# A change to a kernel

A Trainium2 kernel in Tile for eight cores. Each change is traced through the code before it is run; then its result is given, and at the end why.

## The inputs

From the reference program:

~~~python
kernel_name = 'mk_conv_preact_d1_conv_nhwc192_6e5b9d'
~~~

The reference program's inputs, by name, type and shape, before any split over the cores:

~~~text
x: bfloat16 [4, 256, 256, 192]
L0_conv_Wq: bfloat16 [192, 192]
L0_conv_bq: bfloat16 [192]
L0_conv_Wk: bfloat16 [192, 192]
L0_conv_bk: bfloat16 [192]
L0_conv_Wv: bfloat16 [192, 192]
L0_conv_bv: bfloat16 [192]
L0_conv_Wo: bfloat16 [192, 192]
L0_conv_bo: bfloat16 [192]
L0_conv_rel_table: bfloat16 [6, 15, 15]
~~~

## The kernel

This version passes the check below.

~~~python
import ml_dtypes
import numpy as np
from concourse import bass, mybir
from concourse.kernels.custom_comms.operand import get_peer_info
from concourse.libnrt import PhysicalAddress, logical_to_physical_core_id
BF = mybir.dt.bfloat16
F32 = mybir.dt.float32
ET = mybir.EngineType
ACTF = mybir.ActivationFunctionType
ALU = mybir.AluOpType
AX = mybir.AxisListType
NB = 4
LA = 13
XB = 17
GORD = (0, 1, 2, 3, 7, 4, 5, 6)
NG = 32
SCALE = 32.0 ** -0.5
def input_shard_spec():
    return {}
def rank_pa(arm, r):
    return PhysicalAddress.from_phys(logical_to_physical_core_id(arm.logical - arm.logical % 8 + r))
def row_parts(gr):
    if gr < 7:
        return [(32 * gr + 4, 0, 32)]
    return [(228, 0, 28), (0, 28, 4)]
def host_consts():
    bf = ml_dtypes.bfloat16
    c = {}
    p = np.arange(128)
    g = np.arange(32)
    vm = np.zeros((128, 96), np.float32)
    for h in range(3):
        vm[(p % 64) // 16 == h, h * 32:(h + 1) * 32] = 1
    km = np.concatenate([p[:, None] // 32 == np.arange(4)[None], p[:, None] % 64 // 32 == np.arange(2)[None]], 1).astype(np.float32)
    ga = np.zeros((128, 256), np.float32)
    ga[:32, 0:128] = p[None] // 6 == g[:, None]
    ga[:32, 128:256] = (128 + p[None] % 64) // 6 == g[:, None]
    c["f"] = np.concatenate([vm, km, p[:, None] % 32 == 0, ga], 1).astype(np.float32)
    col = np.arange(64)
    sel = np.zeros((128, 8, 64), np.float32)
    for w in range(8):
        sel[((col % 16) // 4) * 32 + w * 4 + col % 4, w, col] = 1
    t = np.arange(64)
    j, i = t // 8, t % 8
    kn = np.arange(16)
    j2, i2 = kn // 4, kn % 4
    mrow = ((i[:, None] < 4) != (i2[None] < 2)) * -1e30
    mcol = ((j[:, None] < 4) != (j2[None] < 2)) * -1e30
    mr = np.tile(mrow, (2, 6))
    mc = np.tile(mcol, (2, 6))
    mr[:64] = 0
    c["b"] = np.concatenate([np.eye(128), np.ones((128, 32)), mr, sel.reshape(128, 512)], 1).astype(bf)
    tab = np.zeros((8, 128, 96), np.float32)
    tab[7] = mc
    c["mcol"] = tab.astype(bf)
    return c
def kernel(tc, ins, outs):
    nc = tc.nc
    out = outs[0]
    x = ins["x"]
    W = {n: ins["L0_conv_W" + n] for n in "qkvo"}
    B = {n: ins["L0_conv_b" + n] for n in "qkvo"}
    rel = ins["L0_conv_rel_table"]
    hc = {k: nc.inline_tensor(v, name="c_" + k) for k, v in host_consts().items()}
    pid = nc.partition_id()
    is0 = pid == 0
    with (
        tc.sbuf_pool(name="const", bufs=1) as cp,
        tc.sbuf_pool(name="x", bufs=XB) as xp,
        tc.sbuf_pool(name="work", bufs=2) as wp,
        tc.psum_pool(name="gram", bufs=1) as gp,
        tc.psum_pool(name="ps", bufs=7) as sp,
    ):
        cb = cp.tile([128, 768], BF, name="cb")
        cf = cp.tile([128, 359], F32, name="cf")
        mcol = cp.tile([128, 96], BF, name="mcol")
        ident, ones, mrow, selw = cb[:, 0:128], cb[:, 128:160], cb[:, 160:256], cb[:, 256:768]
        vmask, kmask, sel4 = cf[:, 0:96], cf[:, 96:102], cf[:, 102:103]
        gTA, gTB = cf[0:32, 103:231], cf[0:32, 231:359]
        qTA = cp.tile([128, 16, 64], BF, name="qTA")
        qTB = cp.tile([128, 16, 32], BF, name="qTB")
        Kbd = cp.tile([128, 6, 256], BF, name="Kbd")
        Vbd = [cp.tile([128, 16, 96], BF, name=f"Vbd{i}") for i in range(2)]
        P = [cp.tile([128, 8, 2, 64], BF, name="P")] * 2
        aT = [cp.tile([97, 2, 1024], BF, name="aT")] * 2
        osb = [cp.tile([128, 1536], BF, name=f"osb{i}") for i in range(2)]
        land = [cp.tile([128, 7, 1536], BF, name=f"land{i}") for i in range(NB)]
        smine = [cp.tile([32, 2], F32, name=f"smine{i}") for i in range(4)]
        sall = [cp.tile([32, 8, 2], F32, name=f"sall{i}") for i in range(4)]
        xdB = [cp.tile([128, 2, 2, 64], BF, name=f"xdB{i}") for i in range(2)]
        half = cp.tile([32, 1], F32, name="half")
        nc.gpsimd.memset(half[:], -0.5)
        nc.gpsimd.memset(P[0][:, :, :, 48:64], 0.0)
        nc.gpsimd.memset(aT[0][96:97, 0], 1.0)
        for i in range(2):
            nc.gpsimd.memset(xdB[i][:], 0.0)
        xg = {}
        def load(G, eng, eng2=None, eng3=None):
            eng2, eng3 = eng2 or eng, eng3 or eng
            b, g = divmod(G, 8)
            t = xp.tile([128, 8, 192], BF, name="xg", tag="xg")
            xg[G] = t
            tf = t[:].rearrange("p j c -> p (j c)")
            c0 = pid * 32
            c1 = ((pid + 1) % 8) * 32
            parts = row_parts(GORD[g])
            if len(parts) == 1:
                r0 = parts[0][0]
                xr = x[b].rearrange("h w c -> (h w) c")[bass.ds(c0 + (r0 * 256 + 4), 32 * 256)].rearrange("(h w j) c -> h w j c", h=32, j=8)
                eng.dma_start(out=tf[:, 0:768], in_=xr[:, 0:4, 0:4, :].rearrange("h w j c -> w h (j c)"))
                eng2.dma_start(out=tf[0:96, 768:1536], in_=xr[:, 0:3, 4:8, :].rearrange("h w j c -> w h (j c)"))
                eng3.dma_start(out=tf[96:128, 768:1536], in_=x[b, r0:r0 + 32, bass.ds(c1, 4), :].rearrange("h j c -> h (j c)"))
                return
            for r0, lo, n in parts:
                xr = x[b, r0:r0 + n]
                for w in range(3):
                    (eng, eng2)[w % 2].dma_start(out=tf[w * 32 + lo:w * 32 + lo + n], in_=xr[:, bass.ds(c0 + 4 + 8 * w, 8), :].rearrange("h j c -> h (j c)"))
                eng3.dma_start(out=tf[96 + lo:96 + lo + n, 0:768], in_=xr[:, bass.ds(c0 + 28, 4), :].rearrange("h j c -> h (j c)"))
                eng3.dma_start(out=tf[96 + lo:96 + lo + n, 768:1536], in_=xr[:, bass.ds(c1, 4), :].rearrange("h j c -> h (j c)"))
        wA = cp.tile([128, 3, 192], BF, name="wA")
        wB = cp.tile([128, 3, 192], BF, name="wB")
        woA = cp.tile([97, 192], BF, name="woA")
        woB = cp.tile([96, 192], BF, name="woB")
        braw = cp.tile([128, 6], BF, name="braw")
        brev = cp.tile([64, 6, 16], BF, name="brev")
        nc.scalar.dma_start(out=cb[:], in_=hc["b"][:, :])
        for G in range(8):
            load(G, nc.sync, nc.scalar, nc.gpsimd)
        nc.gpsimd.dma_start(out=cf[:], in_=hc["f"][:, :])
        for k, n in enumerate("qkv"):
            nc.sync.dma_start(out=wA[:, k, :], in_=W[n][0:128, :])
            for u in range(2):
                nc.sync.dma_start(out=wB[u * 64:u * 64 + 64, k, :], in_=W[n][128:192, :])
        nc.vector.memset(braw[:], 0.0)
        for k, n in enumerate("qk"):
            nc.gpsimd.dma_start(out=braw[:, 2 * k:2 * k + 1], in_=B[n][0:128].rearrange("(p o) -> p o", o=1), allow_slow_non_contiguous=True)
            for u in range(2):
                nc.gpsimd.dma_start(out=braw[u * 64:u * 64 + 64, 2 * k + 1:2 * k + 2], in_=B[n][128:192].rearrange("(p o) -> p o", o=1),
                                    allow_slow_non_contiguous=True)
        nc.gpsimd.dma_start(out=braw[0:96, 4:6], in_=B["v"].rearrange("(c p) -> p c", p=96), allow_slow_non_contiguous=True)
        load(8, nc.sync)
        load(9, nc.sync)
        for h in range(6):
            for kk in range(2):
                nc.sync.dma_start(
                    out=brev[:, h, kk * 8:(kk + 1) * 8],
                    in_=bass.AP(rel[:].tensor, rel[:].offset + h * 225 + (kk + 6) * 15, [[1, 8], [15, 8], [1, 8]]),
                    allow_slow_non_contiguous=True)
        for G in range(10, XB):
            load(G, nc.sync)
        nc.gpsimd.dma_start(out=mcol[:], in_=hc["mcol"][bass.ds(pid, 1)].rearrange("o p f -> (o p) f"))
        nc.gpsimd.dma_start(out=woA[96:97, :], in_=B["o"].rearrange("(o d) -> o d", o=1))
        nc.gpsimd.dma_start(out=woA[0:96, :], in_=W["o"][0:96, :])
        nc.gpsimd.dma_start(out=woB[:], in_=W["o"][96:192, :])
        ball = cp.tile([128, 6], F32, name="ball")
        bias2 = cp.tile([128, 2, 2, 4, 96], BF, name="bias2")
        def late_consts():
            nc.vector.tensor_scalar(out=ball[:, 0:2], in0=braw[:, 0:2], scalar1=SCALE, scalar2=None, op0=ALU.mult)
            nc.vector.tensor_copy(out=ball[:, 2:6], in_=braw[:, 2:6])
        def bias_tiles():
            bias = wp.tile([64, 6, 16], BF, name="bias", tag="bias", bufs=1)
            for kn in range(16):
                j2, i2 = divmod(kn, 4)
                kr = 15 - (i2 * 4 + j2)
                nc.scalar.activation(out=bias[:, :, kn:kn + 1], in_=brev[:, :, kr:kr + 1], func=ACTF.Copy)
            bps = sp.tile([128, 512], F32, name="bps", tag="ps")
            for w2 in range(2):
                nc.tensor.matmul(out=bps[64 * w2:64 * w2 + 64, 0:96], lhsT=ident[0:64, 0:64],
                                 rhs=bias[:].rearrange("p h k -> p (h k)"), start=True, stop=True)
            nc.scalar.activation(out=bias2[:, 0].rearrange("p s a f -> p (s a) f"), in_=bps[:, 0:96].unsqueeze(1).to_broadcast([128, 8, 96]), func=ACTF.Copy)
            nc.gpsimd.tensor_tensor(out=bias2[:, 0, 1, 2:4, :], in0=bias2[:, 0, 1, 2:4, :], in1=mcol[:].unsqueeze(1).to_broadcast([128, 2, 96]), op=ALU.add)
        def wrap_bias():
            nc.gpsimd.tensor_copy(out=bias2[:, 1], in_=bias2[:, 0])
            rb = bias2[:, 1].rearrange("p s (a o) f -> p (s a) o f", o=2)[:, :, 1, :]
            nc.gpsimd.tensor_tensor(out=rb, in0=rb, in1=mrow.unsqueeze(1).to_broadcast([128, 4, 96]), op=ALU.add)
        gram, Wf, bvec, xT, xd = {}, {}, {}, {}, {}
        def bank(name):
            return sp.tile([128, 512], F32, name=name, tag="ps")
        def bankh(name):
            return sp.tile([128, 1024], BF, name=name, tag="ps")
        sqs, fold = {}, {}
        def squares(G, eng=None):
            sqs[G] = wp.tile([128, 1536], BF, name="sq", tag="sq")
            xf = xg[G][:].rearrange("p j c -> p (j c)")
            if eng == "act":
                nc.scalar.activation(out=sqs[G][:], in_=xf, func=ACTF.Square)
                return
            (eng or nc.gpsimd).tensor_tensor(out=sqs[G][:], in0=xf, in1=xf, op=ALU.mult)
        def sums(G):
            b, g = divmod(G, 8)
            if g == 0:
                gram[b] = gp.tile([128, 512], F32, name="gram", tag="gram")
            gm = gram[b]
            sq = sqs[G]
            xf = xg[G][:].rearrange("p j c -> p (j c)")
            for v, (t, c0) in enumerate(((xf, 0), (sq[:], 192))):
                for j in range(8):
                    q = j % 4
                    nc.tensor.matmul(out=gm[q * 32:q * 32 + 32, c0:c0 + 192], lhsT=ones, rhs=t[:, j * 192:(j + 1) * 192],
                                     start=(g == 0 and v == 0 and j < 4), stop=(g == 7 and v == 1 and j >= 4), skip_group_check=True)
        def stats_red(b):
            gm = gram[b]
            red = fold[b] = wp.tile([128, 2, 32], F32, name="red", tag="red")
            nc.vector.tensor_reduce(out=red[:].rearrange("p s g -> p (s g)"), in_=gm[:, 0:384].rearrange("p (g f) -> p g f", f=6),
                                    axis=AX.X, op=ALU.add)
        def stats_send(cc, b):
            red = fold[b]
            ps = bank("ps")
            for v in range(2):
                nc.tensor.matmul(out=ps[0:32, v:v + 1], lhsT=red[:, v, :], rhs=sel4,
                                 start=(v == 0), stop=(v == 1), skip_group_check=True)
            nc.vector.tensor_copy(out=smine[b][:], in_=ps[0:32, 0:2])
            cc.remote_dma_broadcast_einops(sall[b][:], smine[b][:], remote_sem=cc.sems[2 * NB + 1 + b], repeat="R p f -> S p R f")
            cc.wait_inc(cc.sems[2 * NB + 1 + b], 16, acquire=[sall[b][:]])
        def fold1(b):
            n = 6.0 * 65536.0
            mv = wp.tile([32, 2], F32, name="mv", tag="mv")
            nc.vector.tensor_reduce(out=mv[:], in_=sall[b][:].rearrange("p r f -> p f r"), axis=AX.X, op=ALU.add)
            rm = wp.tile([32, 2], F32, name="rm", tag="rm")
            msq = wp.tile([32, 1], F32, name="msq", tag="msq")
            nc.vector.tensor_scalar(out=rm[:, 1:2], in0=mv[:, 0:1], scalar1=-1.0 / n, scalar2=None, op0=ALU.mult)
            nc.vector.tensor_tensor(out=msq[:], in0=rm[:, 1:2], in1=rm[:, 1:2], op=ALU.mult)
            nc.vector.scalar_tensor_tensor(out=msq[:], in0=mv[:, 1:2], scalar=1.0 / n, in1=msq[:], op0=ALU.mult, op1=ALU.subtract)
            nc.vector.tensor_scalar(out=msq[:], in0=msq[:], scalar1=0.0, scalar2=1e-5, op0=ALU.max, op1=ALU.add)
            nc.gpsimd.tensor_tensor(out=rm[:, 0:1], in0=msq[:], in1=half[:], op=ALU.pow)
            fold[b] = rm
        def fold2(b):
            rm = fold[b]
            ps = bank("ps2")
            nc.tensor.matmul(out=ps[:, 0:2], lhsT=gTA, rhs=rm[:], start=True, stop=False, skip_group_check=True)
            nc.tensor.matmul(out=ps[:, 2:4], lhsT=gTB, rhs=rm[:], start=False, stop=True, skip_group_check=True)
            ch = wp.tile([128, 2, 2], F32, name="ch", tag="ch")
            nc.vector.tensor_copy(out=ch[:].rearrange("p k s -> p (k s)"), in_=ps[:, 0:4])
            wf = wp.tile([128, 2, 576], BF, name="wf", tag="wf")
            for k, w in enumerate((wA, wB)):
                nc.vector.tensor_scalar(out=wf[:, k, 0:192], in0=w[:, 0, :], scalar1=ch[:, k, 0:1], scalar2=SCALE, op0=ALU.mult, op1=ALU.mult)
                nc.vector.tensor_scalar(out=wf[:, k, 192:576], in0=w[:, 1:3, :].rearrange("p k d -> p (k d)"), scalar1=ch[:, k, 0:1],
                                        scalar2=None, op0=ALU.mult)
            hl = wp.tile([128, 2, 2], BF, name="hl", tag="hl")
            nc.vector.tensor_copy(out=hl[:, :, 0], in_=ch[:, :, 1])
            nc.vector.tensor_tensor(out=hl[:, :, 1], in0=ch[:, :, 1], in1=hl[:, :, 0], op=ALU.subtract)
            nc.vector.tensor_scalar(out=hl[:, 1, :], in0=hl[:, 1, :], scalar1=0.5, scalar2=None, op0=ALU.mult)
            fold[b] = wf, hl
        def fold3(b):
            wf, hl = fold[b]
            pb = bank("pb")
            jobs = [(0, 128, 0, 0)] + [(128, 192, 64 * u, 2) for u in range(2)] + [(192, 320, 0, 4)]
            jobs += [(320, 384, 64 * u, 6) for u in range(2)] + [(384, 480, 0, 8), (480, 576, 0, 10)]
            for n, (c0, c1, lo, o) in enumerate(jobs):
                for k in range(2):
                    nc.tensor.matmul(out=pb[lo:lo + c1 - c0, o:o + 2], lhsT=wf[:, k, c0:c1], rhs=hl[:, k, :],
                                     start=(n == 0 and k == 0), stop=(n == len(jobs) - 1 and k == 1), skip_group_check=True)
            bb = wp.tile([128, 6], F32, name="bb", tag="bb")
            bv = wp.tile([128, 6], F32, name="bv", tag="bv")
            nc.vector.tensor_reduce(out=bb[:, 0:4], in_=pb[:, 0:8].rearrange("p (m u) -> p m u", u=2), axis=AX.X, op=ALU.add)
            nc.vector.tensor_reduce(out=bb[0:96, 4:6], in_=pb[0:96, 8:12].rearrange("p (m u) -> p m u", u=2), axis=AX.X, op=ALU.add)
            nc.vector.tensor_tensor(out=bv[:, 0:4], in0=bb[:, 0:4], in1=ball[:, 0:4], op=ALU.add)
            nc.vector.tensor_tensor(out=bv[0:96, 4:6], in0=bb[0:96, 4:6], in1=ball[0:96, 4:6], op=ALU.add)
            Wf[b], bvec[b] = wf, bv
        def nrow(G):
            return 8
        xTB = {}
        def pool2(dst, src, nj, ni, wst):
            if ni == 8:
                v = src.rearrange("p j (g f u) -> p j g f u", g=2, u=2)
                nc.vector.tensor_tensor(out=dst.rearrange("p g (j f) -> p j g f", j=nj), in0=v[:, :, :, :, 0], in1=v[:, :, :, :, 1], op=ALU.max)
            else:
                v = src.rearrange("p j (h g w i u) -> p j h g w i u", h=2, g=2, w=8, u=2)
                d = dst.rearrange("p g (j w h i) -> p g j w h i", j=nj, w=8, h=2)
                for h in range(2):
                    for g in range(2):
                        nc.vector.tensor_tensor(out=d[:, g, :, :, h, :], in0=v[:, :, h, g, :, :, 0], in1=v[:, :, h, g, :, :, 1], op=ALU.max)
        def t_A(G):
            xT[G] = wp.tile([128, 1024], BF, name="xT", tag="xT")
            xd[G] = wp.tile([128, 2, 128], BF, name="xd", tag="xd")
            tp = bankh("tp")
            for j in range(8):
                nc.tensor.transpose(out=tp[:, j * 128:(j + 1) * 128], in_=xg[G][:, j, 0:128], identity=ident)
            nc.scalar.activation(out=xT[G][:], in_=tp[:], func=ACTF.Copy)
        def pool_A(G):
            m1 = wp.tile([128, 4, 128], BF, name="m1", tag="m1", bufs=1)
            v = xT[G][:].rearrange("p (j u f) -> p j u f", u=2, f=128)
            nc.vector.tensor_tensor(out=m1[:], in0=v[:, :, 0, :], in1=v[:, :, 1, :], op=ALU.max)
            pool2(xd[G][:], m1[:], 4, nrow(G), None)
        def t_B(G):
            xTB[G] = wp.tile([128, 512], BF, name="xTB", tag="xTB")
            tp = bankh("tpb")
            for j in range(4):
                for q in range(2):
                    nc.tensor.transpose(out=tp[64 * q:64 * q + 64, j * 128:(j + 1) * 128], in_=xg[G][:, q * 4 + j, 128:192], identity=ident)
            nc.scalar.activation(out=xTB[G][:], in_=tp[:, 0:512], func=ACTF.Copy)
        def pool_B(G):
            m1 = wp.tile([128, 2, 128], BF, name="m1b", tag="m1b")
            v = xTB[G][:].rearrange("p (j u f) -> p j u f", u=2, f=128)
            nc.vector.tensor_tensor(out=m1[:], in0=v[:, :, 0, :], in1=v[:, :, 1, :], op=ALU.max)
            for q in range(2):
                pool2(xdB[G % 2][64 * q:64 * q + 64, :, q, :], m1[64 * q:64 * q + 64], 2, nrow(G), None)
        qb = {}
        def q_main(G):
            wf, bv = Wf[G // 8], bvec[G // 8]
            qb = [bank("qp") for _ in range(2)]
            for h in range(2):
                nc.tensor.matmul(out=qb[h][:], lhsT=wf[:, 0, 0:128], rhs=xT[G][:, h * 512:(h + 1) * 512], start=True, stop=False, skip_group_check=True)
            for h in range(2):
                nc.tensor.matmul(out=qb[h][:], lhsT=wf[64 * h:64 * h + 64, 1, 0:128], rhs=xTB[G][64 * h:64 * h + 64, :],
                                 start=False, stop=True, skip_group_check=True)
            for h in range(2):
                nc.scalar.activation(out=qTA[:].rearrange("p w (a i) -> p a w i", i=8)[:, h * 4:(h + 1) * 4],
                                     in_=qb[h][:].rearrange("p (a w i) -> p a w i", w=16, i=8), func=ACTF.Identity, bias=bv[:, 0:1])
        def q_rest(G):
            wf, bv = Wf[G // 8], bvec[G // 8]
            qb = bank("qr")
            for h in range(2):
                nc.tensor.matmul(out=qb[64 * h:64 * h + 64, :], lhsT=wf[:, 0, 128:192], rhs=xT[G][:, h * 512:(h + 1) * 512],
                                 start=True, stop=False, skip_group_check=True)
            for h in range(2):
                nc.tensor.matmul(out=qb[64 * h:64 * h + 64, :], lhsT=wf[64 * h:64 * h + 64, 1, 128:192], rhs=xTB[G][64 * h:64 * h + 64, :],
                                 start=False, stop=True, skip_group_check=True)
            nc.scalar.activation(out=qTB[:].rearrange("p w (a i) -> p a w i", i=8),
                                 in_=qb[:].rearrange("p (a w i) -> p a w i", w=16, i=8), func=ACTF.Identity, bias=bv[:, 1:2])
        def keys(G):
            b, u = G // 8, G % 2
            wf, bv = Wf[b], bvec[b]
            kp = bank("kp")
            src = (xd[G][:].rearrange("p g k -> p (g k)"), xdB[u][:].rearrange("p g q k -> p (g q k)"))
            for k in range(2):
                nc.tensor.matmul(out=kp[:, 0:256], lhsT=wf[:, k, 192:320], rhs=src[k], start=(k == 0), stop=False, skip_group_check=True)
            for k in range(2):
                for h in range(2):
                    nc.tensor.matmul(out=kp[64 * h:64 * h + 64, 256:512], lhsT=wf[:, k, 320:384], rhs=src[k],
                                     start=False, stop=(k == 1), skip_group_check=True)
            kT = wp.tile([128, 2, 256], BF, name="kT", tag="kT", bufs=1)
            for c in range(2):
                nc.scalar.activation(out=kT[:, c, :], in_=kp[:, c * 256:(c + 1) * 256], func=ACTF.Identity, bias=bv[:, 2 + c:3 + c])
            kTs[G] = kT
        kTs = {}
        def kmasked(G):
            kT = kTs[G]
            for c, h0, h1 in ((0, 0, 4), (1, 4, 6)):
                nc.gpsimd.tensor_tensor(out=Kbd[:, h0:h1], in0=kT[:, c].unsqueeze(1).to_broadcast([128, h1 - h0, 256]),
                                        in1=kmask[:, h0:h1].unsqueeze(2).to_broadcast([128, h1 - h0, 256]), op=ALU.mult)
        vt = {}
        def vtok(G):
            b, u = G // 8, G % 2
            wf = Wf[b]
            vp = bank("vt")
            for g in range(2):
                for k in range(2):
                    nc.tensor.matmul(out=vp[:, g * 192:(g + 1) * 192],
                                     lhsT=xd[G][:, g, :] if k == 0 else xdB[u][:, g].rearrange("p q k -> p (q k)"),
                                     rhs=wf[:, k, 384:576], start=(g == 0 and k == 0), stop=(g == 1 and k == 1), skip_group_check=True)
            vt[G] = wp.tile([128, 2, 192], BF, name="vt", tag="vt", bufs=1)
            nc.scalar.activation(out=vt[G][:].rearrange("p g d -> p (g d)"), in_=vp[:, 0:384], func=ACTF.Copy)
        def vals(G, w4):
            u = G % 2
            vp = bank("vp")
            for w in range(4):
                g, w8 = divmod(w4 * 4 + w, 8)
                for c in range(2):
                    nc.tensor.matmul(out=vp[64 * c:64 * c + 64, w * 96:(w + 1) * 96], lhsT=selw[:, w8 * 64:(w8 + 1) * 64],
                                     rhs=vt[G][:, g, c * 96:(c + 1) * 96], start=(w == 0), stop=(w == 3), skip_group_check=True)
            vps[w4] = vp
        vps = {}
        def vmasked(G, w4):
            u = G % 2
            vp = vps[w4]
            nc.vector.tensor_tensor(out=Vbd[u][:, w4 * 4:w4 * 4 + 4, :], in0=vp[:, 0:384].rearrange("p (w d) -> p w d", d=96),
                                    in1=vmask.unsqueeze(1).to_broadcast([128, 4, 96]), op=ALU.mult)
        Ss = {}
        def kw(lo, hi, h0, h1, w):
            g, w8 = divmod(w, 8)
            return Kbd[lo:hi, h0:h1].rearrange("p h (g j w i) -> p h g j w i", g=2, j=4, w=8)[:, :, g, :, w8, :]
        def scores(G, s):
            g = G % 8
            u = G % 2
            S = Ss[G, s] = bank("S")
            for w2 in range(2):
                lo, hi = 64 * w2, 64 * w2 + 64
                nc.tensor.matmul(out=S[lo:hi, 0:384], lhsT=ident[:, lo:hi], rhs=bias2[:, int(GORD[g] == 7), s],
                                 start=True, stop=False, skip_group_check=True)
            for a in range(4):
                for w2 in range(2):
                    w = (s * 4 + a) * 2 + w2
                    nc.tensor.matmul(out=S[64 * w2:64 * w2 + 64, a * 96:a * 96 + 64], lhsT=qTA[:, w, :], rhs=kw(0, 128, 0, 4, w),
                                     start=False, stop=False, skip_group_check=True)
                for w2 in range(2):
                    w = (s * 4 + a) * 2 + w2
                    for h in range(2):
                        lo = 64 * w2 + 32 * h
                        nc.tensor.matmul(out=S[lo:lo + 32, a * 96 + 64:a * 96 + 96], lhsT=qTB[64 * h:64 * h + 64, w, :],
                                         rhs=kw(64 * h, 64 * h + 64, 4, 6, w), start=False, stop=(a == 3), skip_group_check=True)
        def smax(G, s):
            S = Ss[G, s]
            nm = wp.tile([128, 24], BF, name="nm", tag="nm")
            nc.vector.tensor_reduce(out=nm[:], in_=S[:, 0:384].rearrange("p (h k) -> p h k", k=16), axis=AX.X, op=ALU.max, negate=True)
            Ss[G, s, 1] = nm
        def expo(G, s):
            u = G % 2
            S, nm = Ss[G, s], Ss[G, s, 1]
            nc.tensor.matmul(out=S[:, 0:384], lhsT=ident, rhs=nm[:].unsqueeze(2).to_broadcast([128, 24, 16]),
                             start=False, stop=True, skip_group_check=True)
            nc.scalar.activation(out=P[u][:, s * 4:(s + 1) * 4, :, 0:48], in_=S[:, 0:384].rearrange("p (a c f) -> p a c f", a=4, c=2), func=ACTF.Exp)
        def norm(G, s):
            u = G % 2
            Ph = P[u][:, s * 4:(s + 1) * 4, :, 0:48].rearrange("p a c (h k) -> p (a c) h k", k=16)
            sm = wp.tile([128, 8, 3], F32, name="smt", tag="smt")
            nc.vector.tensor_reduce(out=sm[:], in_=Ph, axis=AX.X, op=ALU.add)
            rs = wp.tile([128, 8, 3], F32, name="rs", tag="rs")
            nc.vector.reciprocal(out=rs[:], in_=sm[:])
            Ss[G, s, 2] = rs
        def normalize(G, s):
            u = G % 2
            rs = Ss[G, s, 2]
            Ph = P[u][:, s * 4:(s + 1) * 4, :, 0:48].rearrange("p a c (h k) -> p (a c) h k", k=16)
            nc.gpsimd.tensor_tensor(out=Ph, in0=Ph, in1=rs[:].unsqueeze(3).to_broadcast([128, 8, 3, 16]), op=ALU.mult)
        PT = {}
        def ptrans(G):
            u = G % 2
            tp = bankh("ptp")
            for a in range(8):
                nc.tensor.transpose(out=tp[:, a * 128:(a + 1) * 128], in_=P[u][:, a].rearrange("p c f -> p (c f)"), identity=ident)
            PT[G] = tp
        def ptcopy(G):
            tp = PT[G]
            PT[G] = wp.tile([128, 8, 128], BF, name="PT", tag="PT", bufs=1)
            nc.vector.tensor_copy(out=PT[G][:].rearrange("p a f -> p (a f)"), in_=tp[:])
        def pv(G, s):
            b, u, ni = G // 8, G % 2, nrow(G)
            bv = bvec[b]
            ap = [bank("ap") for _ in range(2)]
            for wl in range(8):
                w = s * 8 + wl
                a, w2 = divmod(w, 2)
                for c in range(2):
                    nc.tensor.matmul(out=ap[c][0:96, wl * 64:(wl + 1) * 64], lhsT=Vbd[u][64 * c:64 * c + 64, w, :],
                                     rhs=PT[G][64 * c:64 * c + 64, a, 64 * w2:64 * w2 + 64], start=True, stop=True)
            for c in range(2):
                nc.scalar.activation(out=aT[u][0:96, c].rearrange("p (a w i) -> p a w i", w=16, i=ni)[:, :, s * 8:(s + 1) * 8, :],
                                     in_=ap[c][0:96, :].rearrange("p (w a i) -> p a w i", w=8, i=ni), func=ACTF.Identity, bias=bv[0:96, 4 + c:5 + c])
        def proj(G, jj):
            u = G % 2
            fp = bank("fp")
            for q in range(2):
                j = jj * 2 + q
                nc.tensor.matmul(out=fp[:, q * 192:(q + 1) * 192], lhsT=aT[u][0:97, 0, j * 128:(j + 1) * 128], rhs=woA[:],
                                 start=(q == 0), stop=False, skip_group_check=True)
                nc.tensor.matmul(out=fp[:, q * 192:(q + 1) * 192], lhsT=aT[u][0:96, 1, j * 128:(j + 1) * 128], rhs=woB,
                                 start=False, stop=(q == 1), skip_group_check=True)
            fps[jj] = fp
        fps = {}
        def resid(G, jj):
            u = G % 2
            fp = fps[jj]
            nc.vector.tensor_tensor(out=osb[u][:, jj * 384:(jj + 1) * 384], in0=fp[:, 0:384],
                                    in1=xg[G][:, jj * 2:jj * 2 + 2, :].rearrange("p j c -> p (j c)"), op=ALU.add)
        def send(cc, G):
            L = land[G % NB]
            recv, cdone = cc.sems[G % NB], cc.sems[2 * NB]
            for arm in tc.SwitchCoreId([ET.Pool], n=128):
                r = arm.logical % 8
                if r == 0:
                    cc.wait_entry_barrier(synchronizes=[])
                    if NB <= G + 1 < NG:
                        N = G + 1
                        if N > NB:
                            cc.wait_inc(cdone, 7, block_collective=True)
                        for rr in range(1, 8):
                            info = get_peer_info(arm.pa, rank_pa(arm, rr))
                            m = 1 << (info.peer_dma_mask.bit_length() - 1)
                            cc.remote_sem_update(cc.sems[NB + N % NB], pid=info.peer_pid, routing_id=info.peer_routing_id,
                                                 dma_engine_mask=m, release=[land[N % NB][:]], local_sem=cdone)
                    tot = sum(get_peer_info(rank_pa(arm, rr), arm.pa).peer_dma_mask.bit_count() for rr in range(1, 8))
                    cc.wait_inc(recv, tot, acquire=[L[:]])
                    if G == NG - 1:
                        cc.wait_inc(cdone, 7, block_collective=True)
                else:
                    info = get_peer_info(arm.pa, rank_pa(arm, 0))
                    if G >= NB:
                        cc.wait_inc(cc.sems[NB + G % NB], 1, block_collective=True)
                    cc.remote_dma(L[:, r - 1], osb[G % 2][:], remote_sem=recv, pid=info.peer_pid,
                                  routing_id=info.peer_routing_id, dma_engine_mask=info.peer_dma_mask)
        def stores(G):
            b, g = divmod(G, 8)
            L, S = land[G % NB], osb[G % 2]
            ro, wo, hr = 256 * 192, 1536, 32 * 192
            parts = row_parts(GORD[g])
            def st(row, col, dims, src):
                o = out[b, row]
                nc.sync.dma_start(out=bass.AP(o.tensor, o.offset + col * 192, dims), in_=src, cond=is0, cond_hint=False)
            for row, lo, n in parts:
                if len(parts) == 1:
                    st(row, 4, [[wo, 4], [ro, 32], [1, wo]], S[:])
                    for r in range(1, 7):
                        st(row, 32 * r + 4, [[wo, 4], [ro, 32], [1, wo]], L[:, r - 1])
                    st(row, 228, [[wo, 3], [ro, 32], [1, wo]], L[0:96, 6])
                else:
                    for w in range(4):
                        p0 = w * 32 + lo
                        nr = 7 if w < 3 else 6
                        st(row, 4 + 8 * w, [[ro, n], [1, wo]], S[p0:p0 + n])
                        st(row, 36 + 8 * w, [[ro, n], [hr, nr], [1, wo]], L[p0:p0 + n, 0:nr])
                st(row, 252, [[ro, n], [1, 768]], L[96 + lo:96 + lo + n, 6, 0:768])
                st(row, 0, [[ro, n], [1, 768]], L[96 + lo:96 + lo + n, 6, 768:1536])
        with tc.collective(replica_groups=[list(range(8))], shared_outs=[t[:] for t in land] + [t[:] for t in sall],
                           sems=2 * NB + 1 + 4) as cc:
            def on(f, G, *a):
                if 0 <= G < NG:
                    f(G, *a)
            def early(s):
                return [8 + 2 * (s + 2), 9 + 2 * (s + 2)] if s <= 0 else [s + LA]
            def step(s):
                S1, S2, S3 = s + 1, s + 2, s + 3
                fb, fr = divmod(s + LA - 8, 8)
                if not (0 < fb < 4):
                    fr = -1
                if s >= 1:
                    on(load, s + XB - 1, nc.sync)
                if s == -1:
                    bias_tiles()
                if s == 0:
                    wrap_bias()
                if fr == 0:
                    stats_red(fb)
                if fr == 2:
                    fold1(fb)
                if S3 >= 2:
                    on(t_A, S3)
                on(scores, S1, 0)
                on(smax, S1, 0)
                on(scores, S1, 1)
                on(smax, S1, 1)
                if fr == 0:
                    stats_send(cc, fb)
                on(ptrans, s)
                on(ptcopy, s)
                on(keys, S2)
                on(kmasked, S2)
                if fr == 2:
                    fold2(fb)
                if S3 >= 2:
                    on(pool_A, S3)
                on(q_main, S2)
                on(expo, S1, 0)
                on(expo, S1, 1)
                on(norm, S1, 0)
                on(normalize, S1, 0)
                on(pv, s, 0)
                on(vals, S1, 0)
                on(vmasked, S1, 0)
                on(vals, S1, 1)
                on(vmasked, S1, 1)
                for G in early(s):
                    on(sums, G)
                on(norm, S1, 1)
                on(normalize, S1, 1)
                for G in early(s + 1):
                    on(squares, G, ("act" if G % 2 else None) if s < 0 else None)
                on(pv, s, 1)
                on(vals, S1, 2)
                on(vmasked, S1, 2)
                on(vals, S1, 3)
                on(vmasked, S1, 3)
                if S3 >= 2:
                    on(t_B, S3)
                if fr == 2:
                    fold3(fb)
                on(q_rest, S2)
                on(vtok, S2)
                if S3 >= 2:
                    on(pool_B, S3)
                for jj in range(4):
                    on(proj, s, jj)
                    on(resid, s, jj)
            with tc.manual_schedule():
                for G in range(8):
                    squares(G, "act" if G % 2 else nc.vector)
                    sums(G)
                    if G in (3, 5):
                        g = (G - 3) // 2
                        t_B(g)
                        pool_B(g)
                        t_A(g)
                        pool_A(g)
                stats_red(0)
                stats_send(cc, 0)
                late_consts()
                fold1(0)
                fold2(0)
                fold3(0)
                squares(8)
                squares(9, "act")
                for s in range(-2, NG):
                    step(s)
                    if s >= 0:
                        send(cc, s)
                        if s >= 1:
                            stores(s - 1)
                stores(NG - 1)
~~~

## The check

Each version is built for the chip and then run in the instruction-level simulator with its race detector on. The run must end, and the outputs must be finite and agree with the reference within bounds. A version can fail by a data race, a semaphore race, a deadlock, NaN or inf, wrong values, a read of memory that it has not written, or a refusal by the build. The simulator fills memory that was never written with NaN and refuses most reads of bytes that still belong to an earlier tile. Tile gives a tile its slot at its first write; tiles of one tag take their slots in the order in which the code first writes them, while other ready work may be reordered; a deadlock over slots is found when the kernel is built. The race detector takes semaphore waits and drains, with what follows from them, as order. Queue order serves between TensorE's matmuls and transposes, except in the row-tile case below; on another engine it does not order a compute instruction's write after an earlier compute instruction's read, whatever the distance. It also counts as data races, when nothing orders them, two engines on one PSUM bank and 32-partition quadrant, reads included; two matmuls from different row tiles of one tiling mode into one bank and quadrant; and two Pool instructions in which different Q7 cores both read or both write the same 16 partitions, the cores being counted from each operand's start partition. A wait on an engine's compute instruction covers its earlier compute instructions. Most reads of SBUF or PSUM bytes last written under another tensor's name are refused, padding included.

## Change 1, to the kernel above

~~~diff
--- before.py
+++ after.py
@@ -78,7 +78,7 @@
         vmask, kmask, sel4 = cf[:, 0:96], cf[:, 96:102], cf[:, 102:103]
         gTA, gTB = cf[0:32, 103:231], cf[0:32, 231:359]
         qTA = cp.tile([128, 16, 64], BF, name="qTA")
-        qTB = cp.tile([128, 16, 32], BF, name="qTB")
+        qTB = cp.tile([128, 8, 64], BF, name="qTB")
         Kbd = cp.tile([128, 6, 256], BF, name="Kbd")
         Vbd = [cp.tile([128, 16, 96], BF, name=f"Vbd{i}") for i in range(2)]
         P = [cp.tile([128, 8, 2, 64], BF, name="P")] * 2
@@ -125,7 +125,7 @@
         brev = cp.tile([64, 6, 16], BF, name="brev")
         nc.scalar.dma_start(out=cb[:], in_=hc["b"][:, :])
         for G in range(8):
-            load(G, nc.sync, nc.scalar, nc.gpsimd)
+            load(G, nc.sync, nc.sync, nc.gpsimd)
         nc.gpsimd.dma_start(out=cf[:], in_=hc["f"][:, :])
         for k, n in enumerate("qkv"):
             nc.sync.dma_start(out=wA[:, k, :], in_=W[n][0:128, :])
@@ -310,14 +310,16 @@
         def q_rest(G):
             wf, bv = Wf[G // 8], bvec[G // 8]
             qb = bank("qr")
+            xa = xT[G][:].rearrange("p (j w u i) -> p u j w i", w=8, u=2, i=8)
+            xb = xTB[G][:].rearrange("p (j w u i) -> p u j w i", w=8, u=2, i=8)
             for h in range(2):
-                nc.tensor.matmul(out=qb[64 * h:64 * h + 64, :], lhsT=wf[:, 0, 128:192], rhs=xT[G][:, h * 512:(h + 1) * 512],
-                                 start=True, stop=False, skip_group_check=True)
-            for h in range(2):
-                nc.tensor.matmul(out=qb[64 * h:64 * h + 64, :], lhsT=wf[64 * h:64 * h + 64, 1, 128:192], rhs=xTB[G][64 * h:64 * h + 64, :],
-                                 start=False, stop=True, skip_group_check=True)
+                nc.tensor.matmul(out=qb[64 * h:64 * h + 64, :], lhsT=wf[:, 0, 128:192], rhs=xa[:, h], start=True, stop=False, skip_group_check=True)
+            for q in range(2):
+                for h in range(2):
+                    nc.tensor.matmul(out=qb[64 * h:64 * h + 64, q * 256:(q + 1) * 256], lhsT=wf[64 * q:64 * q + 64, 1, 128:192],
+                                     rhs=xb[64 * q:64 * q + 64, h], start=False, stop=(q == 1), skip_group_check=True)
             nc.scalar.activation(out=qTB[:].rearrange("p w (a i) -> p a w i", i=8),
-                                 in_=qb[:].rearrange("p (a w i) -> p a w i", w=16, i=8), func=ACTF.Identity, bias=bv[:, 1:2])
+                                 in_=qb[:].rearrange("p (a w i) -> p a w i", w=8, i=8), func=ACTF.Identity, bias=bv[:, 1:2])
         def keys(G):
             b, u = G // 8, G % 2
             wf, bv = Wf[b], bvec[b]
@@ -384,11 +386,9 @@
                     nc.tensor.matmul(out=S[64 * w2:64 * w2 + 64, a * 96:a * 96 + 64], lhsT=qTA[:, w, :], rhs=kw(0, 128, 0, 4, w),
                                      start=False, stop=False, skip_group_check=True)
                 for w2 in range(2):
-                    w = (s * 4 + a) * 2 + w2
-                    for h in range(2):
-                        lo = 64 * w2 + 32 * h
-                        nc.tensor.matmul(out=S[lo:lo + 32, a * 96 + 64:a * 96 + 96], lhsT=qTB[64 * h:64 * h + 64, w, :],
-                                         rhs=kw(64 * h, 64 * h + 64, 4, 6, w), start=False, stop=(a == 3), skip_group_check=True)
+                    lo, hi = 64 * w2, 64 * w2 + 64
+                    nc.tensor.matmul(out=S[lo:hi, a * 96 + 64:a * 96 + 96], lhsT=qTB[lo:hi, s * 4 + a, :],
+                                     rhs=kw(lo, hi, 4, 6, (s * 4 + a) * 2 + w2), start=False, stop=(a == 3), skip_group_check=True)
         def smax(G, s):
             S = Ss[G, s]
             nm = wp.tile([128, 24], BF, name="nm", tag="nm")
@@ -573,20 +573,25 @@
                     on(resid, s, jj)
             with tc.manual_schedule():
                 for G in range(8):
-                    squares(G, "act" if G % 2 else nc.vector)
+                    squares(G, nc.vector)
                     sums(G)
-                    if G in (3, 5):
-                        g = (G - 3) // 2
-                        t_B(g)
-                        pool_B(g)
-                        t_A(g)
-                        pool_A(g)
+                    if G == 3:
+                        t_B(0)
+                    if G == 5:
+                        t_A(0)
+                    if G == 6:
+                        pool_B(0)
+                        pool_A(0)
                 stats_red(0)
                 stats_send(cc, 0)
+                t_B(1)
+                t_A(1)
                 late_consts()
                 fold1(0)
                 fold2(0)
+                pool_B(1)
                 fold3(0)
+                pool_A(1)
                 squares(8)
                 squares(9, "act")
                 for s in range(-2, NG):
~~~

### Trace

1. The diff, hunk by hunk.
 - `qTB` goes from `[128, 16, 32]` to `[128, 8, 64]`: 512 bf16 per partition, 1024 bytes, both ways.
 - The first eight loads put their second part on `nc.sync` instead of `nc.scalar`.
 - `q_rest` takes the views `xa` and `xb`. It still issues two K=128 matmuls, then four K=64 matmuls in place of two, into one `ps` bank `qr`; the activation splits with w=8.
 - `scores` replaces the four per-`a` matmuls for heads 4 and 5 with two, into bank `S`.
 - The prologue puts squares of G 0..7 on `nc.vector`, and moves the t_A/t_B/pool_A/pool_B calls of groups 0 and 1 (tags `ps`, `xT`, `xTB`, `xd`, `m1`, `m1b`).

2. The `qTB` layout. Does the producer agree with the consumer? Previously partition half h held rows j=4h..4h+3 for all 16 windows. Now `xa = xT[G][:].rearrange("p (j w u i) -> p u j w i", w=8, u=2, i=8)` splits 1024 columns into 8x8x2x8, so window = 2w+u. Output half h receives windows of parity h, with columns (j, w, i) = 512. The activation reads `p (a w i)` with w=8, i=8, giving a=8, and writes `p w (a i)` with (a i)=64. Thus `qTB[64h + c, w, :]` holds all 64 queries of window 2w+h. In `scores`, `qTB[lo:hi, s * 4 + a, :]` at lo=64*w2 is window 2(4s+a)+w2, which is the argument given to `kw`. For s=1, a=3, w2=1 that is index 7, window 15, the last. The layout is consistent.

3. The keys in the new `scores` matmul. `kw(lo, hi, 4, 6, ...)` reads `Kbd` heads 4 and 5 on half w2. `keys` writes both halves of columns 256:512 from `wf[:, k, 320:384]`, and `kmask` columns 4:6 use `p % 64 // 32`, so both halves carry the same keys. Bias chunk `bv[:, 3]` is also filled on both halves. Output is 64 rows by 32 columns, 2x4x4 moving elements. Shapes and values close.

4. Does the new `scores` write one bank and quadrant from two row tiles? w2=0 uses rows 0..63 and writes partitions 0..63, quadrants 0 and 1. w2=1 uses rows 64..127 and writes quadrants 2 and 3. Across a=0..3 each quadrant sees only one 64-row tile. The other writers of `S` contract over 128 partitions, so they use the full row span. This closes on the partition numbers.

5. The data of `q_rest`. `t_B` places row q*4+j on half q, so `xb[64q:64q+64, h]` is 4x8x8=256 columns of rows 4q..4q+3. The output slice `q * 256:(q + 1) * 256` is exactly those rows in the (j, w, i) order. `wB` is loaded on both halves, so `wf[64q:64q+64, 1, 128:192]` is valid for both q. Three free dims on the moving side against a flat output is the form that `kw` already presents with 4x4x4 elements. The sums are arithmetically right: the K=128 matmul starts each half with `start=True`, and h=0 and h=1 lie in different quadrants, so neither clears the other's bits.

6. Which row tiles do the four K=64 matmuls of `q_rest` use, and where do they write?
 - q=0, h=0: operands at partitions 0..63, row tile 0; output partitions 0..63, quadrants 0 and 1, columns 0:256.
 - q=0, h=1: row tile 0; quadrants 2 and 3, columns 0:256.
 - q=1, h=0: row tile 64; quadrants 0 and 1, columns 256:512.
 - q=1, h=1: row tile 64; quadrants 2 and 3, columns 256:512.
 The bank is one, `qb = bank("qr")`, 512 fp32 = 2048 bytes. So the first and third matmul are 64-row, 64-column matmuls of one tiling mode, from different row tiles, into the same bank and quadrants 0 and 1. The second and fourth repeat this on quadrants 2 and 3.

7. Does anything order that pair? The columns are disjoint, so no element dependency joins them. Between them stands one TensorE matmul and no instruction of another engine on this bank; the ScalarE activation comes after all four. Both sit on TensorE, so at most queue order holds, and the check exempts row tiles from it. The Trainium skill's PSUM page says that different row tiles cannot access one PSUM bank at the same time, that software must synchronise them, and that such pairs were measured to raise a collision. Disjoint columns do not help, since the conflict is by bank and quadrant.

8. Did the replaced code have the same form? The old pair used row tile 64h with output half 64h, so row tile 0 met quadrants 0 and 1 and row tile 64 met quadrants 2 and 3. `q_main` gives each h its own bank, and `pv` uses `ap[c]` per row tile c. The new q loop is the first place where two row tiles cross one quadrant.

9. The prologue order. Could it deadlock or starve a slot? Each of `xT`, `xTB`, `xd` has two slots, written first by group 0 and then by group 1; `t_A(2)` comes only at step -1, after the group 0 readers of step -2. `m1` has one slot: `pool_A(0)` finishes it at G==6, before `pool_A(1)`. `sq` has two slots: `squares(G)` waits for `sums(G-2)`, already queued. In the tail TensorE has `t_B(1)`, `t_A(1)`, then the matmuls of fold2 and fold3; VectorE has fold1, fold2, `pool_B(1)`, fold3, `pool_A(1)`. ScalarE evacuates `tpb` and `tp` without needing the later VectorE work. No cycle appears.

10. Reads before writes in the prologue. `pool_A(0)` at G==6 reads `xT[0]` from `t_A(0)` at G==5; `pool_B(0)` reads `xTB[0]` from G==3; `keys(0)` at s=-2 follows both. `ball` is written by `late_consts` before fold3 reads it. The moved loads change only the issuing queue, and Tile puts their waits on the readers.

11. Weighing. Layout, values, slots and operands close in steps 2 to 5, 9 and 10. What remains is step 6: two row tiles of one mode into one bank and quadrant, unordered, in every `q_rest` call from G=0 on. It is fixed by the operand partitions on every schedule, not by timing. The forecast is a data race report on the `qr` bank.

Verdict before the run: it fails with a data race (chance of passing: 5 in 100).

### Result

The version failed with a data race.

~~~text
concourse.bass_interp.WorkerRaceCondition: Worker process crashed during simulation: 1 (exit code 1), 2 (exit code 1), 3 (exit code 1), 4 (exit code 1), 5 (exit code 1), 6 (exit code 1), 7 (exit code 1), 8 (exit code 1)
Worker 1 raised bass_rust.PsumBankConflict: PSUM bank conflict (core 0): PE WRITE(qr_600) and the earlier PE WRITE(qr_600) both use PSUM bank 3, partitions 0-31, and nothing orders them: the earlier instruction is PE instruction #446 and engine PE is only synchronized with PE instructions through #324. PSUM collision: two Tensor Engine matmuls from different row tiles (stationary operands at SBUF partitions 0 and 64, tiling mode 64x64) write the same PSUM bank quadrant (partitions 0-63 and 0-63) without ordering. The PE array runs different row tiles of one tiling mode concurrently; on trn2 th [cut]
Prior Instruction I-603 :  PE Matmult out=[dt.float32@qr_600_set:[[512, 64], [1, 256]]] in=[dt.bfloat16@xTB_351_set:[[512, 64], [16, 32], [1, 8]], dt.bfloat16@wf_500_set+704:[[1152, 64], [1, 64]]] start_tensor_calc=False stop_tensor_calc=False tile_size=(64, 64) tile_position=(0, 0) ldweights=False  layer=timed_kernel
Current Instruction I-605 :  PE Matmult out=[dt.float32@qr_600_set+256:[[512, 64], [1, 256]]] in=[dt.bfloat16@xTB_351_set+32768:[[512, 64], [16, 32], [1, 8]], dt.bfloat16@wf_500_set+74432:[[1152, 64], [1, 64]]] start_tensor_calc=False stop_tensor_calc=True tile_size=(64, 64) tile_position=(64, 0) ldweights=False  layer=timed_kernel
Prior Instruction Traceback:
File "kernel.py", line 598, in kernel
step(s)
File "kernel.py", line 567, in step
on(q_rest, S2)
File "kernel.py", line 508, in on
f(G, *a)
File "kernel.py", line 319, in q_rest
nc.tensor.matmul(out=qb[64 * h:64 * h + 64, q *
~~~

## Trying a fix

Step 6 found it: I-603 (q=0, h=0) and I-605 (q=1, h=0), tile positions (0, 0) and (64, 0), meet in the `qr` bank on partitions 0-63. A repair can give each q its own bank; the `xTB` layout fixes the row tile.

~~~diff
--- before.py
+++ after.py
@@ -310,15 +310,18 @@
         def q_rest(G):
             wf, bv = Wf[G // 8], bvec[G // 8]
-            qb = bank("qr")
+            qb = [bank("qr") for _ in range(2)]
             xa = xT[G][:].rearrange("p (j w u i) -> p u j w i", w=8, u=2, i=8)
             xb = xTB[G][:].rearrange("p (j w u i) -> p u j w i", w=8, u=2, i=8)
-            for h in range(2):
-                nc.tensor.matmul(out=qb[64 * h:64 * h + 64, :], lhsT=wf[:, 0, 128:192], rhs=xa[:, h], start=True, stop=False, skip_group_check=True)
             for q in range(2):
                 for h in range(2):
-                    nc.tensor.matmul(out=qb[64 * h:64 * h + 64, q * 256:(q + 1) * 256], lhsT=wf[64 * q:64 * q + 64, 1, 128:192],
-                                     rhs=xb[64 * q:64 * q + 64, h], start=False, stop=(q == 1), skip_group_check=True)
-            nc.scalar.activation(out=qTB[:].rearrange("p w (a i) -> p a w i", i=8),
-                                 in_=qb[:].rearrange("p (a w i) -> p a w i", w=8, i=8), func=ACTF.Identity, bias=bv[:, 1:2])
+                    nc.tensor.matmul(out=qb[q][64 * h:64 * h + 64, 0:256], lhsT=wf[:, 0, 128:192], rhs=xa[:, h, q * 4:(q + 1) * 4],
+                                     start=True, stop=False, skip_group_check=True)
+            for q in range(2):
+                for h in range(2):
+                    nc.tensor.matmul(out=qb[q][64 * h:64 * h + 64, 0:256], lhsT=wf[64 * q:64 * q + 64, 1, 128:192],
+                                     rhs=xb[64 * q:64 * q + 64, h], start=False, stop=True, skip_group_check=True)
+            for q in range(2):
+                nc.scalar.activation(out=qTB[:].rearrange("p w (a i) -> p a w i", i=8)[:, q * 4:(q + 1) * 4],
+                                     in_=qb[q][:, 0:256].rearrange("p (a w i) -> p a w i", w=8, i=8), func=ACTF.Identity, bias=bv[:, 1:2])
         def keys(G):
             b, u = G // 8, G % 2
~~~

Each `qr` bank now sees K=64 matmuls of row tile 64q only, and h=0 and h=1 stay in different quadrants. Four query rows of eight windows by eight columns fill 256 columns, and two activations cover all eight rows. The call takes two of seven `ps` slots, and the readers of the earlier tiles are already issued, so a slot deadlock is unlikely. A second fault hidden by this early stop, for example in the moved prologue, is the main remaining risk. Chance of passing: 88 in 100.

The patched version passed the check.

The run passed, which confirms that separate banks remove the reported pair and that the views, slots and sums hold in the check; it was not run on a chip. The patch cures the fault without an added wait. Separate banks were not the only possible repair, though: a wait between the matmuls of the two row tiles would also have ordered them. It gives up the single bank: the call now takes two `ps` slots, four K=128 matmuls instead of two, and two activations instead of one. No other printed place needs mending.

## Why change 1 failed

The deciding rule is in the check and on the Trainium skill's PSUM page: different row tiles of one tiling mode must not write one bank and quadrant at once, and TensorE queue order does not serve there. The old lines were protected because row tile 64h wrote output half 64h only.

A chip would be exposed too: the PSUM page measured error 1004 at four or more fp32 columns per matmul, and these write 256. This kernel on a chip: not run.

The trace in hindsight. Step 6 decided it by listing the row tile and output quadrants of the four K=64 matmuls. Step 7 rightly refused disjoint columns and queue order as a defence, and step 8 named the protection that the change removed.

The new layout of `qTB`, the paired `scores` matmuls and the reordered prologue stay unchanged in the patched version, which passed, so the doubts closed in steps 2 to 4, 9 and 10 are settled for the check. No second fault showed.

To carry over. When a change regroups matmuls with K of 64 or less, list for each one the row tile from the operand partitions and the bank and quadrants from the output. Two row tiles of one tiling mode that meet unordered in one bank and quadrant need separate banks, separate quadrants, or a wait or an explicit drain between them, even on disjoint columns.
